# A change to a kernel

A Trainium2 kernel in Tile for eight cores. Each change is traced through the code before it is run; then its result is given, and at the end why.

## The inputs

From the reference program:

~~~python
kernel_name = 'mk_prb_d1_jaxref_r8_17d8d5'
_drawn_inputs = setup_float32
def setup_float32(seed: int=0):
    np.random.seed(seed)
    _w = jnp.asarray
    def _L0_attn_setup():
        import jax, jax.numpy as jnp
        import numpy as np
        D_MODEL = 128
        NUM_HEADS = 16
        D_HEAD = 64
        N_CTX = 256
        BATCH = 4
        NEG_INF = -10000000000.0
        key = jax.random.key(0)
        k1, k2, k3, k4, k5 = jax.random.split(key, 5)
        s = 1.0 / np.sqrt(D_MODEL).astype(np.float32)
        x = jax.random.normal(k1, (BATCH, N_CTX, D_MODEL), dtype=jnp.float32)
        W_K = jax.random.normal(k2, (NUM_HEADS, D_HEAD, D_MODEL), dtype=jnp.float32) * s
        W_Q = jax.random.normal(k3, (NUM_HEADS, D_HEAD, D_MODEL), dtype=jnp.float32) * s
        W_V = jax.random.normal(k4, (NUM_HEADS, D_HEAD, D_MODEL), dtype=jnp.float32) * s
        W_O = jax.random.normal(k5, (D_MODEL, NUM_HEADS * D_HEAD), dtype=jnp.float32) * s
        return {'x': x, 'W_K': W_K, 'W_Q': W_Q, 'W_V': W_V, 'W_O': W_O}
    _L0_attn_in = _L0_attn_setup()
    def _L0_ffn_setup():
        import jax, jax.numpy as jnp
        import numpy as np
        NUM_EXPERTS_TOTAL = 9
        TOP_K = 2
        key = jax.random.key(0)
        k0, k1, k2, k3, k4 = jax.random.split(key, 5)
        B, S, H, I = (2, 256, 128, 352)
        E = NUM_EXPERTS_TOTAL
        x = jax.random.normal(k0, (B, S, H), dtype=jnp.float32)
        Wr = jax.random.normal(k1, (H, E), dtype=jnp.float32) * 0.02
        Wg = jax.random.normal(k2, (E, H, I), dtype=jnp.float32) * 0.02
        Wu = jax.random.normal(k3, (E, H, I), dtype=jnp.float32) * 0.02
        Wd = jax.random.normal(k4, (E, I, H), dtype=jnp.float32) * 0.02
        return {'x': x, 'Wr': Wr, 'Wg': Wg, 'Wu': Wu, 'Wd': Wd}
    _L0_ffn_in = _L0_ffn_setup()
    _d = {'L0_attn_x': _L0_attn_in['x'], 'L0_attn_W_K': _L0_attn_in['W_K'], 'L0_attn_W_Q': _L0_attn_in['W_Q'], 'L0_attn_W_V': _L0_attn_in['W_V'], 'L0_attn_W_O': _L0_attn_in['W_O'], 'L0_ffn_Wr': _L0_ffn_in['Wr'], 'L0_ffn_Wg': _L0_ffn_in['Wg'], 'L0_ffn_Wu': _L0_ffn_in['Wu'], 'L0_ffn_Wd': _L0_ffn_in['Wd']}
    _x0 = _d['L0_attn_x']
    _d['L0_attn_x'] = jax.random.normal(jax.random.fold_in(jax.random.key(0), 1), (2, 1024, 128), dtype=_x0.dtype)
    del _x0
    return _d
def setup_float32(seed=0):
    import zlib
    import numpy as np
    out = dict(_drawn_inputs(seed))
    spreads = {}
    factors = {'L0_ffn_Wr': 8.0, 'L0_ffn_Wg': 8.0, 'L0_ffn_Wu': 8.0, 'L0_ffn_Wd': 8.0}
    for name, (base, spread) in spreads.items():
        noise = np.random.default_rng([zlib.crc32(name.encode()), seed]).standard_normal(out[name].shape)
        drawn = base * np.exp(spread * noise) if base else spread * noise
        out[name] = jnp.asarray(drawn.astype(out[name].dtype))
    for name, factor in factors.items():
        out[name] = (out[name] * factor).astype(out[name].dtype)
    return out
def setup_inputs():
    return {k: jnp.asarray(v).astype(jnp.bfloat16) for k, v in setup_float32(0).items()}
~~~

## The kernel

This version passes the check below.

~~~python
from concourse import bass, mybir
from concourse.libnrt import (
    PhysicalAddress,
    get_dma_mask_from_physical,
    logical_to_physical_core_id,
)
F32 = mybir.dt.float32
BF = mybir.dt.bfloat16
I32 = mybir.dt.int32
U32 = mybir.dt.uint32
AF = mybir.ActivationFunctionType
ALU = mybir.AluOpType
AX = mybir.AxisListType
ET = mybir.EngineType
CORES = 8
GROUP = 4
NE = 9
INTER = 352
N_PRE = 3
LAG = 2
SCORE_BOUND4 = 236.0
def input_shard_spec():
    heads = ("core_b", "hbm")
    return {
        "L0_attn_x": ("core_a", None, None),
        "L0_attn_W_K": (heads, None, None),
        "L0_attn_W_Q": (heads, None, None),
        "L0_attn_W_V": (heads, None, None),
        "L0_attn_W_O": (None, heads),
    }
def _engines(src, dst, want, taken):
    free = get_dma_mask_from_physical(src, dst) & ~taken
    mine = [e for e in range(16) if free >> e & 1][:want]
    assert len(mine) == want
    return sum(1 << e for e in mine)
def _chip(arm):
    rank = arm.logical % CORES
    base = arm.logical - rank
    phys = [
        logical_to_physical_core_id((base + k) % 128, arm.node_id_4, trn_type="TRN2")
        for k in range(CORES)
    ]
    assert phys[rank] == arm.pa.phys
    return rank, phys
def kernel(tc, ins, outs):
    with tc.manual_schedule(engines={ET.PE, ET.Activation, ET.DVE, ET.Pool}):
        _body(tc, ins, outs)
def _body(tc, ins, outs):
    nc = tc.nc
    x, wk, wq, wv, wo = (ins["L0_attn_" + k] for k in ("x", "W_K", "W_Q", "W_V", "W_O"))
    wr, wg, wu, wd = (ins["L0_ffn_" + k] for k in ("Wr", "Wg", "Wu", "Wd"))
    out = outs[0]
    units = [("p", e, None) for e in range(NE)] + [
        ("q", e, e + 1 if e + 1 < NE else None) for e in range(0, NE, 2)
    ]
    cw_d = nc.dram_tensor("cw_d", [NE, 256], BF)
    with (
        tc.sbuf_pool(name="cst", bufs=1) as cst,
        tc.sbuf_pool(name="wrk", bufs=3) as wrk,
        tc.sbuf_pool(name="ptp", bufs=5) as ptp,
        tc.psum_pool(name="ps_s", bufs=2) as ps_s,
        tc.psum_pool(name="ps_z", bufs=2) as ps_z,
        tc.psum_pool(name="ps_m", bufs=2) as ps_m,
        tc.collective(
            replica_groups=[list(range(CORES))],
            shared_outs=[
                (recv := cst.tile([128, GROUP, 256], BF, name="recv"))[:],
                (gath := cst.tile([128, CORES, 256], BF, name="gath"))[:],
            ],
            sems=2,
        ) as cc,
    ):
        xs = cst.tile([128, 8, 128], BF, name="xs")
        xflat = x[0]
        wqs = cst.tile([128, 2, 128], BF, name="wqs")
        wks = cst.tile([128, 2, 128], BF, name="wks")
        wvs = cst.tile([128, 2, 128], BF, name="wvs")
        wos = cst.tile([128, 256], BF, name="wos")
        def load_x(eng, h):
            eng.dma_start(
                out=xs[:, 4 * h : 4 * h + 4, :],
                in_=xflat[512 * h : 512 * h + 512, :].rearrange("(p t) d -> p t d", p=128),
            )
        def load_w(eng, s, w):
            eng.dma_start(out=s[:], in_=w.rearrange("(i j) h d -> (j h) i d", j=2))
        load_x(nc.sync, 0)
        load_w(nc.scalar, wqs, wq)
        load_w(nc.sync, wks, wk)
        load_x(nc.scalar, 1)
        load_w(nc.sync, wvs, wv)
        nc.sync.dma_start(out=wos[:], in_=wo[:, :])
        pid = nc.sync.partition_id()
        xm = cst.tile([128, 2, 128], BF, name="xm")
        nc.sync.dma_start(
            out=xm[:],
            in_=xflat[bass.ds((pid % GROUP) * 256, 256), :].rearrange("(p t) d -> p t d", p=128),
        )
        wrs = cst.tile([128, NE], BF, name="wrs")
        nc.sync.dma_start(out=wrs[:], in_=wr[:, :])
        wgs = cst.tile([128, NE, INTER], BF, name="wgs")
        nc.sync.dma_start(out=wgs[:], in_=wg.rearrange("e d i -> d e i"))
        wus = cst.tile([128, NE, INTER], BF, name="wus")
        nc.sync.dma_start(out=wus[:], in_=wu.rearrange("e d i -> d e i"))
        wds = cst.tile([128, NE, 3, 128], BF, name="wds")
        nc.sync.dma_start(
            out=wds[:, :, 0:2, :], in_=wd[:, 0:256, :].rearrange("e (p c) h -> p e c h", c=2)
        )
        nc.sync.dma_start(
            out=wds[0:96, :, 2, :], in_=wd[:, 256:352, :].rearrange("e p h -> p e h")
        )
        nc.scalar.preload_act_table_set("natural_log_exp_and_others")
        wtile = cst.tile([128, 512], BF, name="wtile")
        nc.vector.memset(wtile[:], 0.0)
        cwp = cst.tile([128, 2, 128], BF, name="cwp")
        nc.vector.memset(cwp[:], 0.0)
        ident = cst.tile([128, 128], BF, name="ident")
        nc.gpsimd.memset(ident[:], 1.0)
        nc.gpsimd.affine_select(
            out=ident[:], in_=ident[:], pattern=[[1, 128]], compare_op=ALU.is_equal,
            fill=0.0, base=0, channel_multiplier=-1,
        )
        eps = cst.tile([128, 1], F32, name="eps")
        nc.gpsimd.memset(eps[:], 1e-5)
        ones_b = cst.tile([128, 128], BF, name="ones_b")
        nc.gpsimd.memset(ones_b[:], 1.0 / 128.0)
        ones_f = cst.tile([128, 1], F32, name="ones_f")
        nc.gpsimd.memset(ones_f[:], 1.0)
        vaug = cst.tile([128, 8, 4, 65], BF, name="vaug")
        nc.gpsimd.memset(vaug[:, :, :, 64:65], 1.0)
        iota9 = cst.tile([128, NE], F32, name="iota9")
        nc.gpsimd.iota(iota9[:], pattern=[[1, NE]], base=0, channel_multiplier=0,
                       allow_small_or_imprecise_dtypes=True)
        def warm(n):
            for _ in range(n):
                wp = ps_z.tile([128, 512], F32, name="z")
                nc.tensor.matmul(wp[:], lhsT=wtile[:, 0:128], rhs=wtile[:], start=True, stop=True)
        wqkT = cst.tile([128, 2, 2, 128], BF, name="wqkT")
        wvoT = cst.tile([128, 2, 2, 128], BF, name="wvoT")
        wvT, woT = wvoT[:, 0], wvoT[:, 1]
        xnT = cst.tile([128, 1024], BF, name="xnT")
        st = cst.tile([128, 10, 6], F32, name="st")
        mv = cst.tile([128, 10, 2], F32, name="mv")
        rstd = cst.tile([128, 10], F32, name="rstd")
        xn = cst.tile([128, 8, 128], BF, name="xn")
        QT = cst.tile([128, 2, 1024], BF, name="QT")
        KT = cst.tile([128, 2, 1024], BF, name="KT")
        def stats(src, k0, k1, base):
            for t in range(k0, k1):
                nc.vector.bn_stats(st[:, t, :], src[:, t - base, :])
        def aggr(k0, k1):
            for t in range(k0, k1):
                nc.vector.bn_aggr(mv[:, t, :], st[:, t, :])
        def inv_std(k0, k1):
            nc.scalar.activation(rstd[:, k0:k1], mv[:, k0:k1, 1], AF.Ln, bias=eps[:])
            nc.scalar.activation(rstd[:, k0:k1], rstd[:, k0:k1], AF.Exp, scale=-0.5)
        def normed(eng, dst, src, k):
            eng.tensor_scalar(
                out=dst, in0=src, scalar1=mv[:, k, 0:1], scalar2=rstd[:, k : k + 1],
                op0=ALU.subtract, op1=ALU.mult,
            )
        def project(h, i, qk, eng):
            cols = slice(512 * h, 512 * h + 512)
            pp = ps_m.tile([128, 512], F32, name="m")
            nc.tensor.matmul(pp[:], lhsT=wqkT[:, qk, i, :], rhs=xnT[:, cols], start=True, stop=True)
            dst = (QT, KT)[qk]
            if eng is nc.scalar:
                eng.copy(dst[:, i, cols], pp[:])
            else:
                eng.tensor_copy(dst[:, i, cols], pp[:])
        def values(kb):
            pp = ps_m.tile([128, 2, 256], F32, name="m")
            for u in range(2):
                nc.tensor.matmul(
                    pp[:, u, :], lhsT=xnT[:, 128 * (kb + u) : 128 * (kb + u) + 128],
                    rhs=wvT.rearrange("p a b -> p (a b)"), start=True, stop=True,
                )
            nc.vector.tensor_copy(
                vaug[:, kb : kb + 2, :, 0:64], pp[:].rearrange("p u (h d) -> p u h d", d=64)
            )
        warm(4)
        pw = ps_m.tile([128, 2, 2, 128], BF, name="m")
        for k, w in enumerate((wqs, wks)):
            for i in range(2):
                nc.tensor.transpose(pw[:, k, i, :], w[:, i, :], ident[:])
        mm = ps_s.tile([128, 2, 512], F32, name="s")
        for i in range(2):
            for j in range(2):
                r = slice(64 * j, 64 * j + 64)
                nc.tensor.matmul(mm[:, j, 128 * i : 128 * i + 128], lhsT=wqs[r, i, :], rhs=wks[r, i, :],
                                 start=True, stop=True)
        stats(xs, 0, 4, 0)
        aggr(0, 4)
        inv_std(0, 4)
        nc.scalar.copy(wqkT[:], pw[:])
        mb = cst.tile([128, 2, 256], BF, name="mb")
        nc.scalar.copy(mb[:], mm[:, :, 0:256])
        stats(xs, 4, 7, 0)
        warm(2)
        normed(nc.gpsimd, xn[:, 3, :], xs[:, 3, :], 3)
        for t in range(3):
            normed(nc.vector, xn[:, t, :], xs[:, t, :], t)
        stats(xs, 7, 8, 0)
        aggr(4, 8)
        pt = ps_m.tile([128, 512], F32, name="m")
        for t in range(4):
            nc.tensor.matmul(pt[:].rearrange("d (p t) -> d t p", t=4)[:, t, :], lhsT=xn[:, t, :], rhs=ident[:],
                             start=True, stop=True)
        nc.scalar.copy(xnT[:, 0:256], pt[:, 0:256])
        nc.vector.tensor_copy(xnT[:, 256:512], pt[:, 256:512])
        gg = ps_s.tile([128, 2, 512], F32, name="s")
        for i in range(2):
            for j in range(2):
                m_h = mb[:, j, 128 * i : 128 * i + 128]
                nc.tensor.matmul(gg[:, j, 128 * i : 128 * i + 128], lhsT=m_h, rhs=m_h, start=True, stop=True)
        inv_std(4, 8)
        for t in range(4, 8):
            normed(nc.gpsimd, xn[:, t, :], xs[:, t, :], t)
        g4 = cst.tile([128, 4], F32, name="g4")
        junk = cst.tile([128, 128], BF, name="junk")
        def square(k):
            i, j = divmod(k, 2)
            nc.scalar.activation(junk[:], gg[:, j, 128 * i : 128 * i + 128], AF.Square,
                                 accum_out=g4[:, k : k + 1])
        square(0)
        project(0, 0, 0, nc.scalar)
        project(0, 0, 1, nc.vector)
        for k in range(1, 4):
            square(k)
        pv = ps_m.tile([128, 2, 2, 128], BF, name="m")
        for i in range(2):
            nc.tensor.transpose(pv[:, 0, i, :], wvs[:, i, :], ident[:])
        for i in range(2):
            nc.tensor.transpose(pv[:, 1, i, :], wos[:, 128 * i : 128 * i + 128], ident[:])
        nc.vector.tensor_copy(wvoT[:], pv[:])
        warm(1)
        zn = cst.tile([128, 8, 256], BF, name="zn")
        zT = cst.tile([128, 2, 1024], BF, name="zT")
        op = cst.tile([128, GROUP, 2, 128], BF, name="op")
        def project_a(c):
            pt = ps_m.tile([128, 2, 256], BF, name="m")
            for u in range(2):
                for i in range(2):
                    nc.tensor.transpose(pt[:, i, 128 * u : 128 * u + 128],
                                        zn[:, 2 * c + u, 128 * i : 128 * i + 128], ident[:])
            nc.vector.tensor_copy(zT[:, :, 256 * c : 256 * c + 256], pt[:])
        def project_b(c):
            po = ps_m.tile([128, 2, 128], F32, name="m")
            for t in range(2):
                for i in range(2):
                    nc.tensor.matmul(
                        po[:, t, :],
                        lhsT=zT[:, i, 256 * c : 256 * c + 256].rearrange("h (p t) -> h t p", t=2)[:, t, :],
                        rhs=woT[:, i, :], start=i == 0, stop=i == 1,
                    )
            nc.vector.tensor_copy(op[:, c, :, :], po[:])
        def scores(qg, hp, kb):
            q0 = max(512 * qg, 128 * kb)
            n = 512 * qg + 512 - q0
            sp = ps_s.tile([128, 2, 512], F32, name="s")
            for j in range(2):
                r = slice(64 * j, 64 * j + 64)
                nc.tensor.matmul(sp[:, j, 0:n], lhsT=KT[r, hp, 128 * kb : 128 * kb + 128],
                                 rhs=QT[r, hp, q0 : q0 + n], start=True, stop=True)
            pt = ptp.tile([128, 2, 512], BF, name="pt")
            nc.scalar.activation(pt[:, :, 0:n], sp[:, :, 0:n], AF.Exp, scale=0.125)
            if 128 * kb >= 512 * qg:
                nc.gpsimd.affine_select(
                    out=pt[:, :, 0:128], in_=pt[:, :, 0:128], pattern=[[0, 2], [1, 128]],
                    compare_op=ALU.is_ge, fill=0.0, base=0, channel_multiplier=-1,
                )
            return pt, q0
        zps = {}
        def weigh(qg, hp, kb, pt, q0):
            if kb == 0:
                zps[qg, hp] = [ps_z.tile([128, 2, 2, 65], F32, name="z") for _ in range(2)]
            zp = zps[qg, hp]
            for qt in range(q0 // 128, 4 * qg + 4):
                w = qt - 4 * qg
                for j in range(2):
                    nc.tensor.matmul(
                        zp[w // 2][:, w % 2, j, :],
                        lhsT=pt[:, j, 128 * qt - q0 : 128 * qt - q0 + 128],
                        rhs=vaug[:, kb, 2 * hp + j, :],
                        start=kb == 0 and w % 2 == 0 and j == 0,
                        stop=kb == qt and w % 2 == 1 and j == 1,
                        skip_group_check=True,
                    )
            if kb >= 4 * qg and kb % 2:
                v = kb % 4 // 2
                rs = wrk.tile([128, 2, 2, 1], F32, name="rs")
                nc.vector.reciprocal(rs[:], zp[v][:, :, :, 64:65])
                qt = 4 * qg + 2 * v
                nc.vector.tensor_tensor(
                    out=zn[:, qt : qt + 2, 128 * hp : 128 * hp + 128].rearrange("p a (j d) -> p a j d", d=64),
                    in0=zp[v][:, :, :, 0:64],
                    in1=rs[:].to_broadcast([128, 2, 2, 64]),
                    op=ALU.mult,
                )
        okf = cst.tile([1, 4], F32, name="okf")
        oki = cst.tile([1, 1], I32, name="oki")
        def bound():
            g1 = ps_m.tile([128, 512], F32, name="m")
            nc.tensor.matmul(g1[0:1, 0:4], lhsT=ones_f[:], rhs=g4[:], start=True, stop=True)
            nc.vector.tensor_scalar(out=okf[:], in0=g1[0:1, 0:4], scalar1=SCORE_BOUND4, scalar2=None, op0=ALU.is_le)
            nc.vector.tensor_reduce(out=oki[:], in_=okf[:], axis=AX.X, op=ALU.min)
        def second_half():
            pt = ps_m.tile([128, 512], F32, name="m")
            for t in range(4):
                nc.tensor.matmul(pt[:].rearrange("d (p t) -> d t p", t=4)[:, t, :], lhsT=xn[:, 4 + t, :], rhs=ident[:],
                             start=True, stop=True)
            nc.vector.tensor_copy(xnT[:, 512:1024], pt[:])
        xmT = cst.tile([128, 2, 128], F32, name="xmT")
        wrc = cst.tile([128, NE], F32, name="wrc")
        lp = {}
        mx = cst.tile([128, 2, 8], F32, name="mx")
        ix = cst.tile([128, 2, 8], U32, name="ix")
        ixf = cst.tile([128, 2, 2], F32, name="ixf")
        dl = cst.tile([128, 2, 1], F32, name="dl")
        w2 = cst.tile([128, 2, 2], F32, name="w2")
        ex = cst.tile([128, 2, 1], F32, name="ex")
        den = cst.tile([128, 2, 1], F32, name="den")
        cw = cst.tile([128, 2, NE], F32, name="cw")
        c2 = cst.tile([128, 2, NE], F32, name="c2")
        xnm = cst.tile([128, 2, 128], BF, name="xnm")
        xmn = cst.tile([128, 256], BF, name="xmn")
        cwT = cst.tile([128, 256], BF, name="cwT")
        cwb = cst.tile([128, NE, 256], BF, name="cwb")
        xe = cst.tile([128, NE, 256], BF, name="xe")
        def route0():
            pt = ps_m.tile([128, 2, 128], BF, name="m")
            for t in range(2):
                nc.tensor.transpose(pt[:, t, :], xm[:, t, :], ident[:])
            nc.vector.tensor_copy(xmT[:], pt[:])
            mu = ps_m.tile([128, NE], F32, name="m")
            nc.tensor.matmul(mu[:], lhsT=ones_b[:], rhs=wrs[:], start=True, stop=True)
            nc.vector.tensor_tensor(out=wrc[:], in0=wrs[:], in1=mu[:], op=ALU.subtract)
        def route1():
            lp[0] = ps_m.tile([128, 2, NE], F32, name="m")
            for t in range(2):
                nc.tensor.matmul(lp[0][:, t, :], lhsT=xmT[:, t, :], rhs=wrc[:], start=True, stop=True)
            for t in range(2):
                nc.vector.max(mx[:, t, :], lp[0][:, t, :])
            for t in range(2):
                nc.vector.max_index(ix[:, t, :], mx[:, t, :], lp[0][:, t, :])
            nc.gpsimd.tensor_sub(dl[:], mx[:, :, 1:2], mx[:, :, 0:1])
            nc.gpsimd.tensor_copy(ixf[:], ix[:, :, 0:2])
        def route_m():
            stats(xm, 8, 10, 8)
            aggr(8, 10)
            inv_std(8, 10)
        def route2():
            for t in range(2):
                nc.scalar.activation(ex[:, t, :], dl[:, t, :], AF.Exp, scale=rstd[:, 8 + t : 9 + t])
            nc.gpsimd.tensor_scalar(out=den[:], in0=ex[:], scalar1=1.0, scalar2=None, op0=ALU.add)
            for t in range(2):
                normed(nc.vector, xnm[:, t, :], xm[:, t, :], 8 + t)
            nc.vector.reciprocal(w2[:, :, 0:1], den[:])
            nc.gpsimd.tensor_mul(w2[:, :, 1:2], ex[:], w2[:, :, 0:1])
            for t in range(2):
                for k, dst in ((0, cw), (1, c2)):
                    nc.gpsimd.tensor_scalar(out=dst[:, t, :], in0=iota9[:], scalar1=ixf[:, t, k : k + 1],
                                            scalar2=w2[:, t, k : k + 1], op0=ALU.is_equal, op1=ALU.mult)
            nc.gpsimd.tensor_add(cwp[:, :, 0:NE], cw[:], c2[:])
        def route3():
            pt = ps_m.tile([128, 2, 128], BF, name="m")
            for t in range(2):
                nc.tensor.transpose(pt[:, t, :], xnm[:, t, :], ident[:])
            nc.vector.tensor_copy(xmn[:], pt[:].rearrange("p a b -> p (a b)"))
        def route4():
            pt = ps_m.tile([128, 2, 128], BF, name="m")
            for t in range(2):
                nc.tensor.transpose(pt[:, t, :], cwp[:, t, :], ident[:])
            nc.vector.tensor_copy(cwT[0:NE, :], pt[0:NE].rearrange("p a b -> p (a b)"))
            nc.sync.dma_start(out=cw_d[:, :], in_=cwT[0:NE, :])
            nc.sync.dma_start(
                out=cwb[:], in_=cw_d[:, :].rearrange("(o e) t -> o e t", o=1).to_broadcast([128, NE, 256])
            )
        def gated(e0, e1):
            nc.gpsimd.tensor_tensor(
                out=xe[:, e0:e1, :], in0=cwb[:, e0:e1, :],
                in1=xmn[:].rearrange("p (o t) -> p o t", o=1).to_broadcast([128, e1 - e0, 256]), op=ALU.mult,
            )
        S, V, DV = nc.scalar, nc.vector, nc.vector
        fill = {
            0: [lambda: values(0), lambda: values(2)],
            1: [lambda: project(0, 1, 0, V), lambda: project(0, 1, 1, V)],
            2: [second_half, bound],
            3: [route_m, route0],
            4: [lambda: project(1, 0, 0, V), route1],
            5: [route2],
            6: [route3],
            7: [],
            8: [route4],
            9: [lambda: project(1, 0, 1, V)],
            10: [lambda: values(4)],
            11: [lambda: values(6)],
            12: [lambda: project_a(0), lambda: project(1, 1, 0, V)],
            13: [lambda: project_b(0)],
            14: [lambda: project(1, 1, 1, V), lambda: project_a(1)],
            15: [lambda: project_b(1)],
            16: [lambda: gated(0, 2)],
            17: [lambda: gated(2, 4)],
            18: [lambda: gated(4, 6)],
            19: [lambda: gated(6, 8)],
            20: [lambda: gated(8, 9)],
        }
        steps = [(qg, hp, kb) for qg in range(2) for hp in range(2) for kb in range(4 * qg + 4)]
        live = []
        for k, s in enumerate(steps):
            live.append(s + scores(*s))
            for f in fill.get(k, []):
                f()
            if len(live) > LAG:
                weigh(*live.pop(0))
        def cols(w, e, c):
            if c == 2:
                return w[:, e, 256:352]
            return w[:, e, 0:256].rearrange("d (p c) -> d c p", c=2)[:, c, :]
        def members(unit):
            kind, a, b = unit
            if kind == "p":
                return 128, [(a, 0), (a, 1)]
            return 96, [(a, 2)] + ([(b, 2)] if b is not None else [])
        def first(dst, unit, w, rhs):
            rows, mem = members(unit)
            for k, (e, c) in enumerate(mem):
                nc.tensor.matmul(dst[0:rows, 256 * k : 256 * k + 256], lhsT=cols(w, e, c), rhs=rhs(e),
                                 start=True, stop=True)
            return rows, 256 * len(mem)
        hid = {}
        def hidden(n_u):
            unit = units[n_u]
            pgu = ps_s.tile([128, 2, 512], F32, name="s")
            rows, n = first(pgu[:, 0, :], unit, wgs, lambda e: xmn[:])
            first(pgu[:, 1, :], unit, wus, lambda e: xe[:, e, :])
            gs = wrk.tile([128, 512], BF, name="gs")
            nc.scalar.activation(gs[0:rows, 0:n], pgu[0:rows, 0, 0:n], AF.Silu)
            hs = cst.tile([128, 512], BF, name="hs%d" % n_u)
            nc.vector.tensor_tensor(out=hs[0:rows, 0:n], in0=gs[0:rows, 0:n], in1=pgu[0:rows, 1, 0:n], op=ALU.mult)
            hid[n_u] = hs
        weigh(*live.pop(0))
        hidden(0)
        project_a(2)
        weigh(*live.pop(0))
        project_b(2)
        hidden(1)
        project_a(3)
        hidden(2)
        project_b(3)
        ok = nc.values_load(oki[0:1, 0:1], min_val=0, max_val=1)
        with tc.If(ok < 1, preferred_fallthrough_block=False):
            causal = cst.tile([128, 128], F32, name="causal")
            nc.gpsimd.memset(causal[:], 3.0e38)
            nc.gpsimd.affine_select(
                out=causal[:], in_=causal[:], pattern=[[-1, 128]], compare_op=ALU.is_ge,
                fill=-3.0e38, base=0, channel_multiplier=1,
            )
            for qt in range(8):
                for hh in range(4):
                    r = slice(64 * (hh % 2), 64 * (hh % 2) + 64)
                    n = 128 * qt + 128
                    sp = ps_s.tile([128, 1024], F32, name="s")
                    for k0 in range(0, n, 512):
                        k1 = min(n, k0 + 512)
                        nc.tensor.matmul(sp[:, k0:k1], lhsT=QT[r, hh // 2, 128 * qt : 128 * qt + 128],
                                         rhs=KT[r, hh // 2, k0:k1], start=True, stop=True)
                    nc.vector.tensor_tensor(out=sp[:, n - 128 : n], in0=sp[:, n - 128 : n], in1=causal[:], op=ALU.min)
                    nc.vector.tensor_scalar(out=sp[:, 0:n], in0=sp[:, 0:n], scalar1=0.125, scalar2=None, op0=ALU.mult)
                    mxr = wrk.tile([128, 1], F32, name="mxr")
                    nc.vector.reduce_max(mxr[:], sp[:, 0:n], axis=AX.X)
                    ngm = wrk.tile([128, 1], F32, name="ngm")
                    nc.vector.tensor_scalar(out=ngm[:], in0=mxr[:], scalar1=-1.0, scalar2=None, op0=ALU.mult)
                    pb = wrk.tile([128, 1024], BF, name="pb")
                    rsum = wrk.tile([128, 1], F32, name="rsum")
                    nc.scalar.activation(pb[:, 0:n], sp[:, 0:n], AF.Exp, bias=ngm[:], accum_out=rsum[:])
                    rin = wrk.tile([128, 1], F32, name="rin")
                    nc.vector.reciprocal(rin[:], rsum[:])
                    pT = wrk.tile([128, 8, 128], BF, name="pT")
                    tp = ps_m.tile([128, 8, 128], BF, name="m")
                    for kb in range(qt + 1):
                        nc.tensor.transpose(tp[:, kb, :], pb[:, 128 * kb : 128 * kb + 128], ident[:])
                    nc.vector.tensor_copy(pT[:, 0 : qt + 1, :], tp[:, 0 : qt + 1, :])
                    zz = ps_z.tile([128, 64], F32, name="z")
                    for kb in range(qt + 1):
                        nc.tensor.matmul(zz[:], lhsT=pT[:, kb, :], rhs=vaug[:, kb, hh, 0:64],
                                         start=kb == 0, stop=kb == qt)
                    nc.vector.tensor_scalar(out=zn[:, qt, 64 * hh : 64 * hh + 64], in0=zz[:], scalar1=rin[:],
                                            scalar2=None, op0=ALU.mult)
                if qt % 2:
                    project_a(qt // 2)
                    project_b(qt // 2)
        for arm in tc.SwitchCoreId([ET.Pool], n=512):
            rank, phys = _chip(arm)
            b = rank // GROUP
            taken, sends = 0, []
            for c in range(GROUP):
                dst = phys[GROUP * b + c]
                m = _engines(phys[rank], dst, 4, taken)
                taken |= m
                pa = PhysicalAddress.from_phys(dst)
                sends.append(bass.RemoteDMATransfer(
                    dma_engine_mask=m, srcs=[op[:, c, :, :].rearrange("p t d -> p (t d)")],
                    dsts=[bass.Dst(recv[:, rank % GROUP, :], rid=arm.pa.rid, pnc=pa.pnc, write_sem=cc.sems[0].sem)],
                ))
            cc.remote_dma_fused(sends)
        cc.wait_inc(cc.sems[0], 16, acquire=[recv[:]])
        acc = [ps_z.tile([128, 128], F32, name="z") for _ in range(2)]
        def down(n_u, stop):
            rows, mem = members(units[n_u])
            hs = hid[n_u]
            for k, (e, c) in enumerate(mem):
                for t in range(2):
                    nc.tensor.matmul(
                        acc[t][:], lhsT=hs[0:rows, 256 * k + 128 * t : 256 * k + 128 * t + 128],
                        rhs=wds[0:rows, e, c, :], start=False, stop=stop and k == len(mem) - 1,
                    )
        for t in range(2):
            nc.tensor.matmul(acc[t][:], lhsT=ident[:], rhs=xm[:, t, :], start=True, stop=False)
        last = len(units) - 1
        for n_u in range(N_PRE, len(units)):
            hidden(n_u)
            if n_u == N_PRE:
                for m in range(N_PRE - 2):
                    down(m, False)
            if n_u == 9:
                for s in range(GROUP):
                    for t in range(2):
                        nc.tensor.matmul(acc[t][:], lhsT=ident[:], rhs=recv[:, s, 128 * t : 128 * t + 128],
                                         start=False, stop=False)
            down(n_u - 2, False)
        down(last - 1, False)
        down(last, True)
        res = cst.tile([128, 256], BF, name="res")
        nc.vector.tensor_copy(res[:, 0:128], acc[0][:])
        nc.scalar.copy(res[:, 128:256], acc[1][:])
        for arm in tc.SwitchCoreId([ET.Pool, ET.SP], n=512):
            rank, phys = _chip(arm)
            masks = [get_dma_mask_from_physical(p, phys[0]) for p in phys]
            pa = PhysicalAddress.from_phys(phys[0])
            cc.remote_dma(gath[:, rank, :], res[:], remote_sem=cc.sems[1], pid=pa.pnc,
                          routing_id=arm.pa.rid, dma_engine_mask=masks[rank])
            if rank == 0:
                cc.wait_inc(cc.sems[1], sum(bin(m).count("1") for m in masks), acquire=[gath[:]])
                nc.sync.dma_start(
                    out=out.rearrange("b (c p t) d -> p (b c) (t d)", c=GROUP, t=2), in_=gath[:]
                )
~~~

## The check

Each version is built for the chip and then run in the instruction-level simulator with its race detector on. The run must end, and the outputs must be finite and agree with the reference within bounds. A version can fail by a data race, a semaphore race, a deadlock, NaN or inf, wrong values, a read of memory that it has not written, or a refusal by the build. The simulator fills memory that was never written with NaN and refuses most reads of bytes that still belong to an earlier tile. Tile gives a tile its slot at its first write; tiles of one tag take their slots in the order in which the code first writes them, while other ready work may be reordered; a deadlock over slots is found when the kernel is built.

## Change 1, to the kernel above

~~~diff
--- before.py
+++ after.py
@@ -16,7 +16,7 @@
 GROUP = 4
 NE = 9
 INTER = 352
-N_PRE = 3
+N_PRE = 2
 LAG = 2
 SCORE_BOUND4 = 236.0
 def input_shard_spec():
@@ -201,18 +201,21 @@
             normed(nc.vector, xn[:, t, :], xs[:, t, :], t)
         stats(xs, 7, 8, 0)
         aggr(4, 8)
-        pt = ps_m.tile([128, 512], F32, name="m")
+        pts = [ps_z.tile([128, 256], F32, name="z") for _ in range(2)]
         for t in range(4):
-            nc.tensor.matmul(pt[:].rearrange("d (p t) -> d t p", t=4)[:, t, :], lhsT=xn[:, t, :], rhs=ident[:],
-                             start=True, stop=True)
-        nc.scalar.copy(xnT[:, 0:256], pt[:, 0:256])
-        nc.vector.tensor_copy(xnT[:, 256:512], pt[:, 256:512])
+            for u in range(2):
+                nc.tensor.matmul(pts[u][:].rearrange("d (p t) -> d t p", t=4)[:, t, :], lhsT=xn[:, t, :],
+                                 rhs=ident[:, 64 * u : 64 * u + 64], start=True, stop=True)
+        nc.scalar.copy(xnT[:, 0:256], pts[0][:])
+        nc.vector.tensor_copy(xnT[:, 256:512], pts[1][:])
+        stats(xm, 8, 10, 8)
+        aggr(8, 10)
         gg = ps_s.tile([128, 2, 512], F32, name="s")
         for i in range(2):
             for j in range(2):
                 m_h = mb[:, j, 128 * i : 128 * i + 128]
                 nc.tensor.matmul(gg[:, j, 128 * i : 128 * i + 128], lhsT=m_h, rhs=m_h, start=True, stop=True)
-        inv_std(4, 8)
+        inv_std(4, 10)
         for t in range(4, 8):
             normed(nc.gpsimd, xn[:, t, :], xs[:, t, :], t)
         g4 = cst.tile([128, 4], F32, name="g4")
@@ -222,8 +225,9 @@
             nc.scalar.activation(junk[:], gg[:, j, 128 * i : 128 * i + 128], AF.Square,
                                  accum_out=g4[:, k : k + 1])
         square(0)
-        project(0, 0, 0, nc.scalar)
-        project(0, 0, 1, nc.vector)
+        warm(1)
+        project(0, 0, 0, nc.vector)
+        project(0, 0, 1, nc.scalar)
         for k in range(1, 4):
             square(k)
         pv = ps_m.tile([128, 2, 2, 128], BF, name="m")
@@ -232,7 +236,6 @@
         for i in range(2):
             nc.tensor.transpose(pv[:, 1, i, :], wos[:, 128 * i : 128 * i + 128], ident[:])
         nc.vector.tensor_copy(wvoT[:], pv[:])
-        warm(1)
         zn = cst.tile([128, 8, 256], BF, name="zn")
         zT = cst.tile([128, 2, 1024], BF, name="zT")
         op = cst.tile([128, GROUP, 2, 128], BF, name="op")
@@ -311,7 +314,7 @@
             nc.vector.tensor_copy(xnT[:, 512:1024], pt[:])
         xmT = cst.tile([128, 2, 128], F32, name="xmT")
         wrc = cst.tile([128, NE], F32, name="wrc")
-        lp = {}
+        lg = cst.tile([128, 2, NE], F32, name="lg")
         mx = cst.tile([128, 2, 8], F32, name="mx")
         ix = cst.tile([128, 2, 8], U32, name="ix")
         ixf = cst.tile([128, 2, 2], F32, name="ixf")
@@ -334,33 +337,31 @@
             mu = ps_m.tile([128, NE], F32, name="m")
             nc.tensor.matmul(mu[:], lhsT=ones_b[:], rhs=wrs[:], start=True, stop=True)
             nc.vector.tensor_tensor(out=wrc[:], in0=wrs[:], in1=mu[:], op=ALU.subtract)
+            for t in range(2):
+                normed(nc.vector, xnm[:, t, :], xm[:, t, :], 8 + t)
         def route1():
-            lp[0] = ps_m.tile([128, 2, NE], F32, name="m")
-            for t in range(2):
-                nc.tensor.matmul(lp[0][:, t, :], lhsT=xmT[:, t, :], rhs=wrc[:], start=True, stop=True)
-            for t in range(2):
-                nc.vector.max(mx[:, t, :], lp[0][:, t, :])
-            for t in range(2):
-                nc.vector.max_index(ix[:, t, :], mx[:, t, :], lp[0][:, t, :])
-            nc.gpsimd.tensor_sub(dl[:], mx[:, :, 1:2], mx[:, :, 0:1])
-            nc.gpsimd.tensor_copy(ixf[:], ix[:, :, 0:2])
-        def route_m():
-            stats(xm, 8, 10, 8)
-            aggr(8, 10)
-            inv_std(8, 10)
+            lp = ps_m.tile([128, 2, NE], F32, name="m")
+            for t in range(2):
+                nc.tensor.matmul(lp[:, t, :], lhsT=xmT[:, t, :], rhs=wrc[:], start=True, stop=True)
+            nc.vector.tensor_copy(lg[:], lp[:])
         def route2():
             for t in range(2):
-                nc.scalar.activation(ex[:, t, :], dl[:, t, :], AF.Exp, scale=rstd[:, 8 + t : 9 + t])
-            nc.gpsimd.tensor_scalar(out=den[:], in0=ex[:], scalar1=1.0, scalar2=None, op0=ALU.add)
-            for t in range(2):
-                normed(nc.vector, xnm[:, t, :], xm[:, t, :], 8 + t)
+                nc.vector.max(mx[:, t, :], lg[:, t, :])
+            for t in range(2):
+                nc.vector.max_index(ix[:, t, :], mx[:, t, :], lg[:, t, :])
+            nc.vector.tensor_sub(dl[:], mx[:, :, 1:2], mx[:, :, 0:1])
+            nc.vector.tensor_copy(ixf[:], ix[:, :, 0:2])
+            nc.vector.tensor_mul(dl[:], dl[:], rstd[:, 8:10].rearrange("p (t o) -> p t o", o=1))
+            nc.scalar.activation(ex[:], dl[:], AF.Exp)
+        def route2b():
+            nc.vector.tensor_scalar(out=den[:], in0=ex[:], scalar1=1.0, scalar2=None, op0=ALU.add)
             nc.vector.reciprocal(w2[:, :, 0:1], den[:])
-            nc.gpsimd.tensor_mul(w2[:, :, 1:2], ex[:], w2[:, :, 0:1])
+            nc.vector.tensor_mul(w2[:, :, 1:2], ex[:], w2[:, :, 0:1])
             for t in range(2):
                 for k, dst in ((0, cw), (1, c2)):
-                    nc.gpsimd.tensor_scalar(out=dst[:, t, :], in0=iota9[:], scalar1=ixf[:, t, k : k + 1],
+                    nc.vector.tensor_scalar(out=dst[:, t, :], in0=iota9[:], scalar1=ixf[:, t, k : k + 1],
                                             scalar2=w2[:, t, k : k + 1], op0=ALU.is_equal, op1=ALU.mult)
-            nc.gpsimd.tensor_add(cwp[:, :, 0:NE], cw[:], c2[:])
+            nc.vector.tensor_add(cwp[:, :, 0:NE], cw[:], c2[:])
         def route3():
             pt = ps_m.tile([128, 2, 128], BF, name="m")
             for t in range(2):
@@ -384,25 +385,25 @@
         fill = {
             0: [lambda: values(0), lambda: values(2)],
             1: [lambda: project(0, 1, 0, V), lambda: project(0, 1, 1, V)],
-            2: [second_half, bound],
-            3: [route_m, route0],
-            4: [lambda: project(1, 0, 0, V), route1],
-            5: [route2],
-            6: [route3],
-            7: [],
-            8: [route4],
-            9: [lambda: project(1, 0, 1, V)],
-            10: [lambda: values(4)],
-            11: [lambda: values(6)],
-            12: [lambda: project_a(0), lambda: project(1, 1, 0, V)],
-            13: [lambda: project_b(0)],
-            14: [lambda: project(1, 1, 1, V), lambda: project_a(1)],
+            2: [second_half],
+            3: [lambda: project(1, 0, 0, V)],
+            4: [bound],
+            5: [route0],
+            6: [route1],
+            7: [route2],
+            8: [route2b],
+            9: [lambda: project(1, 0, 1, V), route4],
+            10: [lambda: values(4), route3],
+            11: [lambda: values(6), lambda: project_a(0)],
+            12: [lambda: project(1, 1, 0, V), lambda: project_b(0)],
+            13: [lambda: project_a(1)],
+            14: [lambda: project(1, 1, 1, V)],
             15: [lambda: project_b(1)],
-            16: [lambda: gated(0, 2)],
-            17: [lambda: gated(2, 4)],
-            18: [lambda: gated(4, 6)],
-            19: [lambda: gated(6, 8)],
-            20: [lambda: gated(8, 9)],
+            17: [lambda: gated(0, 2)],
+            18: [lambda: gated(2, 4)],
+            19: [lambda: gated(4, 6)],
+            20: [lambda: gated(6, 8)],
+            21: [lambda: gated(8, 9)],
         }
         steps = [(qg, hp, kb) for qg in range(2) for hp in range(2) for kb in range(4 * qg + 4)]
         live = []
@@ -435,60 +436,64 @@
             first(pgu[:, 1, :], unit, wus, lambda e: xe[:, e, :])
             gs = wrk.tile([128, 512], BF, name="gs")
             nc.scalar.activation(gs[0:rows, 0:n], pgu[0:rows, 0, 0:n], AF.Silu)
+            hid[n_u] = rows, n, gs, pgu
+        def mult(n_u):
+            rows, n, gs, pgu = hid[n_u]
             hs = cst.tile([128, 512], BF, name="hs%d" % n_u)
             nc.vector.tensor_tensor(out=hs[0:rows, 0:n], in0=gs[0:rows, 0:n], in1=pgu[0:rows, 1, 0:n], op=ALU.mult)
             hid[n_u] = hs
         weigh(*live.pop(0))
-        hidden(0)
         project_a(2)
         weigh(*live.pop(0))
+        hidden(0)
         project_b(2)
+        project_a(3)
         hidden(1)
-        project_a(3)
-        hidden(2)
+        mult(0)
         project_b(3)
         ok = nc.values_load(oki[0:1, 0:1], min_val=0, max_val=1)
-        with tc.If(ok < 1, preferred_fallthrough_block=False):
-            causal = cst.tile([128, 128], F32, name="causal")
+        with tc.If(ok < 1):
+            causal = cst.tile([128, 1920], F32, name="causal")
             nc.gpsimd.memset(causal[:], 3.0e38)
             nc.gpsimd.affine_select(
-                out=causal[:], in_=causal[:], pattern=[[-1, 128]], compare_op=ALU.is_ge,
-                fill=-3.0e38, base=0, channel_multiplier=1,
+                out=causal[:], in_=causal[:], pattern=[[-1, 1920]], compare_op=ALU.is_ge,
+                fill=-3.0e38, base=896, channel_multiplier=1,
             )
-            for qt in range(8):
+            with tc.For_i(0, 8, 1) as qt:
+                qc = cst.tile([128, 2, 128], BF, name="qc")
+                nc.vector.tensor_copy(qc[:], QT[:, :, bass.ds(qt * 128, 128)])
                 for hh in range(4):
                     r = slice(64 * (hh % 2), 64 * (hh % 2) + 64)
-                    n = 128 * qt + 128
                     sp = ps_s.tile([128, 1024], F32, name="s")
-                    for k0 in range(0, n, 512):
-                        k1 = min(n, k0 + 512)
-                        nc.tensor.matmul(sp[:, k0:k1], lhsT=QT[r, hh // 2, 128 * qt : 128 * qt + 128],
-                                         rhs=KT[r, hh // 2, k0:k1], start=True, stop=True)
-                    nc.vector.tensor_tensor(out=sp[:, n - 128 : n], in0=sp[:, n - 128 : n], in1=causal[:], op=ALU.min)
-                    nc.vector.tensor_scalar(out=sp[:, 0:n], in0=sp[:, 0:n], scalar1=0.125, scalar2=None, op0=ALU.mult)
-                    mxr = wrk.tile([128, 1], F32, name="mxr")
-                    nc.vector.reduce_max(mxr[:], sp[:, 0:n], axis=AX.X)
-                    ngm = wrk.tile([128, 1], F32, name="ngm")
-                    nc.vector.tensor_scalar(out=ngm[:], in0=mxr[:], scalar1=-1.0, scalar2=None, op0=ALU.mult)
-                    pb = wrk.tile([128, 1024], BF, name="pb")
-                    rsum = wrk.tile([128, 1], F32, name="rsum")
-                    nc.scalar.activation(pb[:, 0:n], sp[:, 0:n], AF.Exp, bias=ngm[:], accum_out=rsum[:])
-                    rin = wrk.tile([128, 1], F32, name="rin")
+                    for k0 in range(0, 1024, 512):
+                        nc.tensor.matmul(sp[:, k0 : k0 + 512], lhsT=qc[r, hh // 2, :],
+                                         rhs=KT[r, hh // 2, k0 : k0 + 512], start=True, stop=True)
+                    sc = cst.tile([128, 1024], F32, name="sc")
+                    nc.vector.tensor_tensor(out=sc[:], in0=sp[:], in1=causal[:, bass.ds(qt * (-128) + 896, 1024)], op=ALU.min)
+                    mxr = cst.tile([128, 1], F32, name="mxr")
+                    nc.vector.reduce_max(mxr[:], sc[:], axis=AX.X)
+                    nc.vector.tensor_scalar(out=sc[:], in0=sc[:], scalar1=mxr[:], scalar2=-3.0e38,
+                                            op0=ALU.subtract, op1=ALU.max)
+                    pb = cst.tile([128, 1024], BF, name="pb")
+                    rsum = cst.tile([128, 1], F32, name="rsum")
+                    nc.scalar.activation(pb[:], sc[:], AF.Exp, scale=0.125, accum_out=rsum[:])
+                    rin = cst.tile([128, 1], F32, name="rin")
                     nc.vector.reciprocal(rin[:], rsum[:])
-                    pT = wrk.tile([128, 8, 128], BF, name="pT")
+                    pT = cst.tile([128, 8, 128], BF, name="pT")
                     tp = ps_m.tile([128, 8, 128], BF, name="m")
-                    for kb in range(qt + 1):
+                    for kb in range(8):
                         nc.tensor.transpose(tp[:, kb, :], pb[:, 128 * kb : 128 * kb + 128], ident[:])
-                    nc.vector.tensor_copy(pT[:, 0 : qt + 1, :], tp[:, 0 : qt + 1, :])
+                    nc.vector.tensor_copy(pT[:], tp[:])
                     zz = ps_z.tile([128, 64], F32, name="z")
-                    for kb in range(qt + 1):
+                    for kb in range(8):
                         nc.tensor.matmul(zz[:], lhsT=pT[:, kb, :], rhs=vaug[:, kb, hh, 0:64],
-                                         start=kb == 0, stop=kb == qt)
-                    nc.vector.tensor_scalar(out=zn[:, qt, 64 * hh : 64 * hh + 64], in0=zz[:], scalar1=rin[:],
+                                         start=kb == 0, stop=kb == 7)
+                    nc.vector.tensor_scalar(out=zn[:, bass.ds(qt, 1), 64 * hh : 64 * hh + 64],
+                                            in0=zz[:].rearrange("p (o d) -> p o d", o=1), scalar1=rin[:],
                                             scalar2=None, op0=ALU.mult)
-                if qt % 2:
-                    project_a(qt // 2)
-                    project_b(qt // 2)
+            for c in range(GROUP):
+                project_a(c)
+                project_b(c)
         for arm in tc.SwitchCoreId([ET.Pool], n=512):
             rank, phys = _chip(arm)
             b = rank // GROUP
@@ -518,10 +523,10 @@
             nc.tensor.matmul(acc[t][:], lhsT=ident[:], rhs=xm[:, t, :], start=True, stop=False)
         last = len(units) - 1
         for n_u in range(N_PRE, len(units)):
+            if n_u == N_PRE:
+                mult(n_u - 1)
             hidden(n_u)
-            if n_u == N_PRE:
-                for m in range(N_PRE - 2):
-                    down(m, False)
+            mult(n_u)
             if n_u == 9:
                 for s in range(GROUP):
                     for t in range(2):
~~~

### Trace

1. Hunks in order.
 - N_PRE goes 3→2.
 - The first xnT fill moves from one `m` bank to two `z` tiles `pts`.
 - `stats`/`aggr` on xm move up; `inv_std(4, 10)` covers rstd 4..9.
 - A `warm(1)` moves, and two projections swap their copy engines.
 - Routing gains `lg`, loses `route_m`, and moves from Pool to Vector as `route2`/`route2b`.
 - The fill table is reordered.
 - `hidden` is split into `hidden` and `mult`, so a `ps_s` tile and a `gs` outlive the call.
 - The If body becomes a `For_i` with a wide `causal`, and its `wrk` tiles move to `cst`.
 - The tail calls `mult` in its loop.

2. `pts`, by hand. For u=0 the rhs is `ident[:, 0:64]`, so the output is [128, 64] at columns 4p+t with p=0..63, giving 256 columns. For u=1, p=64..127 lands in `pts[1]` at 4(p-64)+t, copied to `xnT[:, 256:512]`. This is the old layout, column 4p+t. Each matmul has start and stop set. Does clearing a bank's bits lose data? The Trainium skill on PSUM says a first matmul clears bits and not data, and nothing here accumulates. Four matmuls with t=0..3 fill all 256 columns. ACT reads one bank and DVE the other, so those readers no longer share a bank.

3. `z` slots: `warm(2)` uses both, then `pts` takes both. The moved `warm(1)` needs one, which is released by `nc.scalar.copy(xnT[:, 0:256], pts[0][:])` or the DVE copy. Both precede it in code, and neither depends on that warm matmul. No cycle. Bank total: `ps_s` 2×2, `ps_z` 2, `ps_m` 2, giving 8.

4. Early statistics: who writes xm? Its sync DMA is issued before all of this and waits for no compute. `bn_stats` fills st[8], st[9], and `aggr(8, 10)` fills mv 8..9 before `inv_std(4, 10)` reads `mv[:, 4:10, 1]`. DVE waits longer for the DMA, without a cycle. `aggr(4, 8)` came earlier. `normed` in `route0` reads rstd 8, 9, which are written.

5. Projections: `project(0,0,0)` copies on DVE and `project(0,0,1)` on ACT. `project` takes `nc.scalar` through `eng.copy` and `nc.vector` through `tensor_copy`. The two `m` tiles are separate banks. `pv` then waits for the first copy, which does not need `pv`.

6. Routing names. `lg` is written whole, [128,2,9], from `lp` in `route1` (step 6), and read by `max` and `max_index` in `route2` (step 7). mx holds 8 values of 9. `dl` = mx1 − mx0, multiplied by `rstd[:, 8:10]` viewed as [128,2,1]; `ex` is then exp of the product, equal to the old per-t scale. `ixf` is converted from U32 with indices 0..8, exact. Both scalars in `tensor_scalar` are fp32 [128,1] in SBUF. `route2b` computes den, reciprocal, w2[1], cw, c2 and cwp in that order. Are same-engine reads after writes safe? The skill on VectorE says the drain does not make them so and a semaphore is needed; these are ordinary tracked tile accesses outside any critical section, so dependencies are generated. cwp columns 9..127 stay at the memset zero.

7. Fill table against steps: (0,0,*) is 0..3, (0,1,*) 4..7, (1,0,*) 8..15, (1,1,*) 16..23.
 - `second_half` at 2, then Q for (1,0) at 3, used at 8.
 - K for (1,0) at 9, first needed for kb=4 at 12.
 - values(4) at 10 and values(6) at 11; `weigh` of step 12 runs at k=14.
 - project(1,1,0) at 12, used at 16; project(1,1,1) at 14, used at 20.
 - project_a(0) at 11 needs step 5, weighed at 7. project_a(1) at 13 needs step 7, weighed at 9. Each project_b follows its project_a.
 - route4 at 9 reads cwp from 8; route3 at 10 reads xnm from 5.
 - gated starts at 17, after both, and reaches expert 8 at 21.
 - bound at 4 is after g4 and long before `values_load`.

 Nothing is read under a name not yet written.

8. Epilogue. The two leftovers are steps 22 and 23. project_a(2) needs zn 4,5 from step 21, weighed at k=23. project_a(3) follows the weigh of 23. `hidden(0)` takes one `s` slot, `hidden(1)` the other. `mult(0)` frees the first. `mult(1)` is only called after the If.

9. Can the loop inside the If then deadlock over `s` slots? pgu of unit 1 is live across it, so one slot remains. sp for hh=0 takes that slot and is last read by the `min` into `sc`; that reader waits only for sp and causal. hh=1 reuses it after release, likewise hh=2 and 3, and the next trip. A strict ring over two slots would demand the held one at hh=1, but slots are described as taken from a free pool. One free slot is sufficient because no second sp is needed while the first lives. `z` has both slots free (zps is finished, acc not yet written), and `m` alternates normally. gs1 holds one of three `gs` slots, and the branch uses no `gs`.

10. Loop arithmetic. causal keeps column j when 896+p−j ≥ 0. The slice starts at 896−128qt: qt=0 gives 896..1919, qt=3 gives 512..1535, qt=7 gives 0..1023. With j=896−128qt+k the condition is k ≤ 128qt+p, the causal rule. The width fits exactly. `max` with −3e38 keeps the difference finite, and exp then gives 0. `in0=sp` is the only PSUM tensor. Each matmul into `sp` is 512 columns, one bank. The zn output is [128,1,64] against the zz view [128,1,64]. Blocks kb > qt contribute zero weights against fully written vaug. After the loop project_a/b rewrite zT and op for all four chunks.

11. Space: causal grows about 7 KiB, sc adds 4 KiB, qc 0.5 KiB, while pb and pT fall from three copies to one, saving 8 KiB. The growth is small.

12. Tail. n_u=2: `mult(1)` reads the tuple left by hidden(1), then hidden(2), mult(2), down(0), where hid[0] is a real hs. n_u=3: down(1). n_u=9: recv sums, then down(7). n_u=13: down(11), then down(12), down(13, stop). All 14 units come down once. The removed `down` prelude would be range(0) and is not missed. Calling `mult(2)` immediately after hidden(2) matches the old body. hidden(2) may use the free slot, and mult(1) precedes it anyway.

13. Weighing: the riskiest new access is pgu of unit 1 kept over an If holding a dynamic loop. It is closed by the single-tile lifetime of sp ending at `nc.vector.tensor_tensor(out=sc[:], in0=sp[:], ...)` and by `mult(n_u - 1)` coming before `hidden(n_u)`. The register expression `qt * (-128) + 896` and the loop nested in the If depend on builder behaviour not printed, a residual risk. The forecast is a pass.

Verdict before the run: it passes the check (chance of passing: 76 in 100).

### Result

The version deadlocked.

~~~text
concourse.bass_interp.DeadlockException: Deadlock detected!
Tile s_784 (needed by I-764, BassTileConditionalBlock from kernel.py::455) is waiting for a slot of tag 's' (without tag= or offset=, a tile's tag is its name) of pool 'ps_s' (bufs=2); only 1 of that tag's slots is held (by s_735), but this control-flow block can't start until as many are free as its body uses.
If the tiles on a line above must be live at the same time, raise bufs= for their tag or give some of them another tag.
Core 0, ins I-968, BassTileSwitchBlock from kernel.py::497 deadlocked waiting for instruction I-967, InstTensorCopy from kernel.py::258 to complete in instruction I-968
Core 0, ins I-968, BassTileSwitchBlock from kernel.py::497 deadlocked waiting for instruction I-931, InstTensorCopy from kernel.py::258 to complete in instruction I-968
Core 0, ins I-968, BassTileSwitchBlock from kernel.py::497 deadlocked waiting for instruction I-764, BassTileConditionalBlock from kernel.py::455 to start in instruction I-968
Core 0, ins I-1481, InstRemoteWaitInc from kernel.py::511 deadlocked waiting for instruction I-1048, InstRemoteDMAHostgenTriggerAnt from kernel.py::510 to start in instruction I-1481
Core 0, ins I-1481, InstRemoteWaitInc from kernel.py::511 deadlocked waiting for instruction I-1325, InstRemoteDMAHostgenTriggerAnt from kernel.py::510 to start in instruction I-1481
Core 0, ins I-14
~~~

## Trying a fix

The message says that tile `s_784`, needed by the If (I-764), waits for tag `s` of `ps_s` with one of its two slots held, by `s_735`, because the block starts only when as many are free as its body uses. The body writes four `sp` tiles, one per `hh`, so it uses both slots. `hidden(0)` and `hidden(1)` take both; `mult(0)` frees one. The `pgu` of unit 1 keeps the other: its last reader, `mult(1)`, is called as `mult(n_u - 1)` only after the If. The split of `hidden`, with that late call, set it off. The Switch and receive lines follow; the last is cut. Both slots must be free before the block: calling `mult(1)` there supplies that without a ninth bank. `z` and `m` tiles have all their readers before it.

~~~diff
--- before.py
+++ after.py
@@ -452,4 +452,5 @@
         mult(0)
         project_b(3)
+        mult(1)
         ok = nc.values_load(oki[0:1, 0:1], min_val=0, max_val=1)
         with tc.If(ok < 1):
@@ -524,6 +525,4 @@
         last = len(units) - 1
         for n_u in range(N_PRE, len(units)):
-            if n_u == N_PRE:
-                mult(n_u - 1)
             hidden(n_u)
             mult(n_u)
~~~

With `mult(1)` before the If, no `s` tile is live at its start, so both slots come free. `hs1` has its own `cst` tile, and `down(1)` at unit 3 still finds it. The tail runs hidden(2), mult(2), down(0), so each unit is multiplied once. No space or bank is added. The remaining risk is a second fault behind the deadlock, in the dynamic loop inside the If or its register offsets; a pass is likelier. Chance of passing: 85 in 100.

The patched version passed the check.

The run confirms that with no `s` tile held the block is placed and the outputs agree. It does not show whether the branch was entered, so the loop's arithmetic stays unproven, and the patched version was not run on a chip. The patch cures the fault. It gives up the multiply of unit 1 left until after the `If`; moving `hidden(1)` behind the block is another place, untried.

## Why change 1 failed

An `If` is scheduled as one discrete unit: as the message has it, the block "can't start until as many are free as its body uses". A free slot that would serve the body's tiles one after another is therefore not enough at its start. In the kernel before change 1, each `hidden` ended with its own multiply, so the `pgu` of all three early units had its last reader before the branch.

On a chip. The build stops while the instructions are being ordered, so no program exists and nothing reaches a chip.

The trace in hindsight. Step 8 had the decisive fact: "`mult(1)` is only called after the If". Step 9 then dismissed it with "One free slot is sufficient because no second sp is needed while the first lives". That counted slots as if the branch's tiles were scheduled one by one, and assumed, without checking, that a control-flow block may start with fewer free slots than its body uses.

The printed code showed the danger: a tile of a two-slot tag was live over a block that takes four tiles of that tag per trip, and its release was written on the far side. Step 13 repeated the error by offering the lifetime of `sp` as the closing line, together with `mult(n_u - 1)` before `hidden(n_u)`, a call that comes after the block and so cannot free a slot for it. It put the residual risk on the register expression and the nested loop, which the message does not blame and which the patched version keeps.

To carry over. When a tile is written before a control-flow block such as a Tile `If` and its last reader comes after the block, on an engine that `tc.manual_schedule` keeps in written order, the tile holds its slot over the whole block. Compare the slots of its tag that are left free with all the slots of that tag that the tiles first written in the block's body use.
